# A change to a kernel

A Trainium2 kernel in raw Bass. Each change is traced through the code before it is run; then its result is given, and at the end why.

## The inputs

From the reference program:

~~~python
kernel_name = 'mk_macaron_d1_jaxref_r8_57dfd8'
~~~

The reference program's inputs, by name, type and shape:

~~~text
L0_attn_hidden_states: float32 [4, 1024, 128]
L0_attn_Wq: float32 [128, 128]
L0_attn_bq: float32 [128]
L0_attn_Wk: float32 [128, 128]
L0_attn_bk: float32 [128]
L0_attn_Wv: float32 [128, 128]
L0_attn_bv: float32 [128]
L0_attn_Wo: float32 [128, 128]
L0_attn_bo: float32 [128]
L0_ffn_gate_w: float32 [8, 128]
L0_ffn_w_gate: float32 [8, 512, 128]
L0_ffn_w_up: float32 [8, 512, 128]
L0_ffn_w_down: float32 [8, 128, 512]
~~~

## The kernel

This version passes the check below. Parts that the changes do not touch are left out, as marked.

~~~python
import numpy as np
import concourse.bass as bass
from concourse import mybir
from concourse.alu_op_type import AluOpType as ALU
from contextlib import ExitStack
F32 = mybir.dt.float32
BF16 = mybir.dt.bfloat16
I32 = mybir.dt.int32
ACT = mybir.ActivationFunctionType
AX = mybir.AxisListType
B, N, D = 4, 1024, 128
E, I = 8, 512
CAP = N // E * 2
H, HD = 16, 8
P = 128
CH = N // P
T = B * CH
# ... lines 18 to 20 left out
QW = N // 4
EPS = 1e-5
def ffn_phase(nc, tag, src, acc, zd, w, consts, X, mv, first):
    ctx = ExitStack()
    with ctx:
        def sb(name, shape, dt):
            return ctx.enter_context(nc.sbuf_tensor(f"{tag}_{name}", shape, dt))
        def pb(name, shape, dt=F32):
            return ctx.enter_context(nc.psum_tensor(f"{tag}_{name}", shape, dt))
        def sem(name):
            return ctx.enter_context(nc.semaphore(f"{tag}_{name}"))
        ident = sb("ident", [P, P], F32)
        identb = sb("identb", [P, P], BF16)
        same_row = sb("same_row", [P, P], BF16)
        earlier = sb("earlier", [P, P], BF16)
        slots = sb("slots", [P, CAP], BF16)
        gate_t = sb("gate_t", [P, E], F32)
        ones = sb("ones", [P, QW], F32)
        Z = sb("Z", [P, T, D], F32)
        ZT = sb("ZT", [P, T * P], F32)
# ... lines 41 to 80 left out
        half = sb("half", [P, CH * B, E], F32)
# ... lines 82 to 90 left out
        xg = [sb(f"xg{i}", [P, B * SH, D], F32) for i in range(2)]
        wg = [sb(f"wg{i}", [P, I], F32) for i in range(2)]
        wu = [sb(f"wu{i}", [P, I], F32) for i in range(2)]
        wd = [sb(f"wd{i}", [P, IC, D], F32) for i in range(2)]
# ... lines 95 to 97 left out
        ye = sb("ye", [P, 2, 4, D], F32)
        pT = [pb(f"pT{i}", [P, 512]) for i in range(2)]
        pG = [pb(f"pG{i}", [P, 512]) for i in range(2)]
        pU = [pb(f"pU{i}", [P, 512]) for i in range(2)]
        pY = [pb("pY", [P, 512]), pT[1]]
        pI = pb("pI", [P, 512])
        s_early = sem("early")
        s_const = sem("const")
        s_x = [sem(f"x{b}") for b in range(B)] if first else None
        s_copy = sem("copy") if first else None
# ... lines 108 to 112 left out
        s_zt = sem("zt")
# ... lines 114 to 128 left out
        s_pick = sem("pick")
# ... lines 130 to 145 left out
        block = ctx.enter_context(nc.Block())
# ... lines 147 to 152 left out
        @block.sync
        def _(sp):
            for b in range(B):
                if first:
                    sp.dma_start(X[:, b * CH:(b + 1) * CH, :], src_v[b]).then_inc(s_x[b], 16)
                if b == 0:
                    sp.dma_start(ident[:, :], consts["ident"]).then_inc(s_early, 16)
# ... lines 160 to 169 left out
            if first:
# ... lines 171 to 178 left out
        @block.gpsimd
        def _(pool):
# ... lines 181 to 185 left out
            def body(e, par, more):
# ... lines 187 to 192 left out
                for n in range(2):
# ... lines 194 to 197 left out
                    for k in range(4):
                        b = 2 * n + k // SH
                        pool.indirect_dma_start(
                            acc, bass.IndirectOffsetOnAxis(idx[par][:, 4 * n + k:4 * n + k + 1], 0),
                            ye[:, n, k, :], None, compute_op=ALU.add
                        ).then_inc(s_scat[b], 16)
            nc.gpsimd.memset(ones[:, :], 1.0).then_inc(s_const, 16)
            nc.gpsimd.memset(halves[:, :, :], 0.5).then_inc(s_const, 16)
            for b in range(B):
                for half_z in s_z:
                    pool.wait_ge(half_z, b + 1)
                pool.dma_start(zd_v[b], Z[:, b * CH:(b + 1) * CH, :]).then_inc(s_scat[b], 16)
# ... lines 210 to 215 left out
            steps = (
                lambda: GP.tensor_tensor(half[:, :, :], affv, halves[:, :, :], ALU.mult),
                lambda: GP.tensor_copy(vals[:, :, :, 2], half[:, :, :]),
                lambda: GP.tensor_tensor(res1[:, :, :], half[:, :, :], vals[:, :, :, 2], ALU.subtract),
# ... lines 220 to 230 left out
            if first:
# ... lines 232 to 235 left out
        @block.scalar
        def _(act):
            for b in range(B + 1):
                if b < B:
# ... lines 240 to 242 left out
                    for t in range(b * CH + 4, (b + 1) * CH):
                        last = nc.scalar.activation(Z[:, t, :], X[:, t, :], ACT.Identity, bias=shift[:, t:t + 1], scale=rstd[:, t:t + 1])
                    last.then_inc(s_z[1], 1)
                for g in (2 * b - 2, 2 * b - 1):
# ... lines 247 to 249 left out
                    nc.scalar.activation(ZT[:, g * 512:(g + 1) * 512], pT[g % 2][:, :], ACT.Copy).then_inc(s_zt, 1)
            act.wait_ge(s_lsub, 1)
            nc.scalar.activation(lexp[:, :, :], lsub[:, :, :], ACT.Exp).then_inc(s_lexp, 1)
            act.wait_ge(s_aff, 1)
            nc.scalar.activation(sd[:, :], rstd[:, :], ACT.Silu)
            def body(e, par, more):
                for u in range(8):
                    if u in (0, 3):
# ... lines 258 to 260 left out
                        nc.scalar.activation(xt[:, n, :], pT[n][:, :], ACT.Copy).then_inc(s_xt, 1)
# ... lines 262 to 264 left out
            act.nop().then_inc(s_xt, 2)
            experts(act, body)
        @block.tensor
        def _(pe):
            pe.wait_ge(s_early, 16 * 2)
            for g in range(T // 4 + 1):
                if g < T // 4:
                    pe.wait_ge(s_z[g % 2], g // 2 + 1)
                    if g >= 2:
                        pe.wait_ge(s_zt, g - 1)
                    for k in range(4):
                        last = nc.tensor.transpose(pT[g % 2][:, k * P:(k + 1) * P], Z[:, 4 * g + k, :], ident[:, :])
                    last.then_inc(s_tr, 1)
                if g >= 1:
                    pe.wait_ge(s_zt, g)
                    for k in range(4 * g - 4, 4 * g):
                        last = nc.tensor.matmul(pG[0][:, k * E:(k + 1) * E], ZT[:, k * P:(k + 1) * P], gate_t[:, :],
# ... lines 282 to 285 left out
            for c in range(CH):
                j = c // 2
                last = nc.tensor.matmul(pG[1][32 * j:32 * j + 32, (c % 2) * P:(c % 2 + 1) * P],
                                        aff[:, c, :, :].rearrange("p b e -> p (b e)"), ident[:, :],
                                        start=True, stop=True, tile_position=(0, 32 * j))
# ... lines 291 to 306 left out
            def compact(e, first=False):
                pe.wait_ge(s_pick, e + (1 if first else 2))
                for b in range(B):
                    pe.wait_ge(s_onehot, 4 * e + b + 1)
                    dst = pU[0] if first and b >= 2 else pI
                    for s in range(SH):
                        for c in range(CH):
                            last = nc.tensor.matmul(dst[:, (b * SH + s) * 5:(b * SH + s + 1) * 5],
                                                    onehot[:, b, c, s * P:(s + 1) * P], valsE[:, c * B + b, :],
                                                    start=(c == 0), stop=(c == CH - 1))
                    if first and b == 1:
                        last.then_inc(s_comp0, 1)
                last.then_inc(s_comp, 1)
            def body(e, par, more):
                def turn_tokens(n):
# ... lines 322 to 325 left out
                    for k in range(4):
                        last = nc.tensor.transpose(pT[n][:, k * P:(k + 1) * P], xg[par][:, 4 * n + k, :], ident[:, :])
# ... lines 328 to 343 left out
                for n in range(2):
                    pe.wait_ge(s_hid, 8 * e + 4 * n + 6)
                    for k in range(4):
                        for i in range(IC):
                            last = nc.tensor.matmul(pY[n][:, k * D:(k + 1) * D], hid[:, n, i, k * P:(k + 1) * P], wd[par][:, i, :],
                                                    start=(i == 0), stop=(i == IC - 1))
                    last.then_inc(s_down, 1)
            pe.nop().then_inc(s_up, 8)
            pe.nop().then_inc(s_xtr, 2)
            pe.nop().then_inc(s_down, 2)
            compact(0, first=True)
            experts(pe, body)
        @block.vector
        def _(dve):
# ... lines 358 to 367 left out
            def deviations(b):
                ts = range(b * CH, (b + 1) * CH)
                bs = slice(b * CH, (b + 1) * CH)
                if first:
                    dve.wait_ge(s_x[b], 16)
                    for t in ts:
                        last = V.bn_stats(stats[:, t, :], X[:, t, :])
# ... lines 375 to 378 left out
                V.tensor_scalar(veps[:, bs], mv[:, bs, 1], EPS, None, ALU.add).then_inc(s_ve, 1)
            for b in range(B):
                bs = slice(b * CH, (b + 1) * CH)
# ... lines 382 to 385 left out
                for t in range(b * CH, b * CH + 4):
                    last = V.tensor_scalar(Z[:, t, :], X[:, t, :], mv[:, t, 0:1], rstd[:, t:t + 1], ALU.subtract, ALU.mult)
# ... lines 388 to 390 left out
            link(V.reduce_max(lmax[:, :], logits, AX.X))
            V.tensor_tensor(lsub[:, :, :], logits, lmax[:, :].unsqueeze(2).to_broadcast([P, T, E]), ALU.subtract).then_inc(s_lsub, 1)
            dve.wait_ge(s_lexp, 1)
            link(V.reduce_sum(lsum[:, :], lexp[:, :, :], AX.X))
# ... lines 395 to 403 left out
            def decide(r, values, out):
                for j in range(3):
                    last = V.tensor_scalar(out[:, j, :], values[:, :], cand[:, j:j + 1].bitcast(F32), None, ALU.is_ge, ALU.add,
# ... lines 407 to 414 left out
                V.reduce_max(step[:, :], held[:, :], AX.X).then_inc(s_dve, 1)
# ... lines 416 to 428 left out
            V.tensor_scalar(gt[:, :], affT[:, :], thr_f, None, ALU.is_gt, ALU.add, accum_out=cgt[:, :])
            V.tensor_scalar(eq[:, :], affT[:, :], thr_f, None, ALU.is_equal, ALU.add, accum_out=ceq[:, :]).then_inc(s_cnt, 1)
            dve.wait_ge(s_tot, ROUNDS + 1)
            V.tensor_scalar(need[:, :], pU[1][:, 0:1], -1.0, float(CAP), ALU.mult, ALU.add)
            link(V.tensor_copy(eqoff[:, :], pY[0][:, 0:1]))
            link(V.tensor_tensor_scan(eqrank[:, :], ones[:, :], eq[:, :], eqoff[:, :], ALU.mult, ALU.add))
            link(V.scalar_tensor_tensor(seleq[:, :], eqrank[:, :], need[:, :], eq[:, :], ALU.is_le, ALU.mult))
            V.scalar_tensor_tensor(sel[:, :], gt[:, :], 1.0, seleq[:, :], ALU.mult, ALU.add,
# ... lines 437 to 439 left out
            link(V.tensor_tensor_scan(rank[:, :], ones[:, :], sel[:, :], seloff[:, :], ALU.mult, ALU.add))
            V.tensor_tensor(slotp[:, :], rank[:, :], sel[:, :], ALU.mult).then_inc(s_slotp, 1)
            dve.wait_ge(s_slotT, 1)
            link(V.tensor_scalar(slotT[:, :, :, :].rearrange("p c b e -> p (c b e)"), pG[0][:, 0:CH * BE], -1.0, None, ALU.add))
            n_link = chain[0]
            def expert_values(e, count):
                V.tensor_copy(slotE[:, :], slotT[:, :, :, :].rearrange("p c b e -> p (c b) e")[:, :, e])
                V.tensor_copy(valsE[:, :, :], vals[:, :, e, :] if isinstance(e, int) else
# ... lines 448 to 454 left out
            def pick(par, ks, bank=pI):
                return V.tensor_copy(picked[par][:, ks, :], bank[:, 5 * ks.start:5 * ks.stop].rearrange("p (k f) -> p k f", f=5))
            def token_numbers(dst, par, ks):
                return V.tensor_tensor(dst[par][:, ks], picked[par][:, ks, 0], picked[par][:, ks, 1], ALU.add)
            every = slice(0, B * SH)
            def body(e, par, more):
                if more:
                    dve.wait_ge(s_comp, e + 2)
                    pick(1 - par, every).then_inc(s_pick, 1)
# ... lines 464 to 468 left out
                elif more == 0:
# ... lines 470 to 481 left out
                V.tensor_tensor(gsum[:, :], picked[par][:, :, 2], picked[par][:, :, 3], ALU.add).then_inc(s_dve, 1)
                dve.wait_ge(s_dve, k + 1)
                V.tensor_tensor(gain[par][:, :], gsum[:, :], picked[par][:, :, 4], ALU.add).then_inc(s_dve, 1)
                dve.wait_ge(s_dve, k + 2)
                for n in range(2):
# ... lines 487 to 489 left out
                    for k in range(4):
                        last = V.tensor_scalar(ye[:, n, k, :], pY[n][:, k * D:(k + 1) * D], gain[par][:, 4 * n + k:4 * n + k + 1],
                                               None, ALU.mult)
                    last.then_inc(s_ye, 1)
            dve.nop().then_inc(s_pick, 1)
            dve.nop().then_inc(s_hid, 2)
            dve.nop().then_inc(s_ye, 1)
# ... lines 497 to 501 left out
            for n, done in ((0, s_comp0), (1, s_comp)):
# ... lines 503 to 505 left out
                ks = slice(4 * n, 4 * n + 4)
                pick(0, ks, (pI, pU[0])[n]).then_inc(s_pick, 1)
# ... lines 508 to 513 left out
def attention_phase(nc, src, out, qk, vp, md, ud, w, consts, X, mv):
    ctx = ExitStack()
    with ctx:
        def sb(name, shape, dt):
            return ctx.enter_context(nc.sbuf_tensor(f"at_{name}", shape, dt))
        def pb(name, shape, dt=F32):
            return ctx.enter_context(nc.psum_tensor(f"at_{name}", shape, dt))
        def sem(name):
            return ctx.enter_context(nc.semaphore(f"at_{name}"))
        ident = sb("ident", [P, P], F32)
        identb = sb("identb", [P, P], BF16)
        turn = sb("turn", [P, P], F32)
        cos = sb("cos", [P, N], F32)
        sin = sb("sin", [P, N], F32)
        wq = sb("wq", [P, 2, D], F32)
        wqT = sb("wqT", [P, 2, D], F32)
        wr = sb("wr", [P, 2, D], F32)
        bq = sb("bq", [P, 2], F32)
        br = sb("br", [P, 2], F32)
        wv = sb("wv", [P, D], F32)
        bv = sb("bv", [P, D], F32)
        wo = sb("wo", [P, D], F32)
        bo = sb("bo", [P, D], F32)
        Z = sb("Z", [P, 2, CH, D], F32)
        ZT = sb("ZT", [P, 2, N], F32)
        stats = sb("stats", [P, T, 6], F32)
        veps = sb("veps", [P, T], F32)
        sd = sb("sd", [P, T], F32)
        rstd = sb("rstd", [P, T], F32)
        shift = sb("shift", [P, T], F32)
# ... lines 544 to 551 stand in the diff
        mx2 = sb("mx2", [P, 3, 4, CH, 2], F32)
        mx = sb("mx", [P, 4, CH], F32)
        ones = sb("ones", [P, 4, CH], F32)
        mres = sb("mres", [P, 4, CH], F32)
        mparts = sb("mparts", [P, 4, 3, CH], BF16)
        mT = sb("mT", [96, P], BF16)
        scratch = Pt[:, :, :, :].rearrange("p a j n -> p (a j) n")
# ... lines 559 to 566 stand in the diff
        s_late = sem("late")
        s_wr = sem("wr")
        s_x = [sem(f"x{b}") for b in range(B)]
        s_ve = sem("ve")
# ... lines 571 to 574 left out
        s_zt = sem("zt")
        s_proj = sem("proj")
        s_turn = sem("turn")
        s_lcos = sem("lcos")
        s_lsin = sem("lsin")
# ... lines 580 to 583 left out
        s_parts = sem("parts")
        s_partst = [sem(f"partst{i}") for i in range(3)]
# ... lines 586 to 589 left out
        s_ld = [sem(f"ld{i}") for i in range(3)]
        s_pool = sem("pool")
        s_z0 = sem("z0")
        s_A = sem("A")
        s_Ar = sem("Ar")
        s_mp = sem("mp")
        s_mx = sem("mx")
        s_rows = sem("rows")
        s_mt = sem("mt")
        s_mT = sem("mT")
        s_md = sem("md")
        s_mrow = [sem(f"mrow{i}") for i in range(3)]
        s_S = sem("S")
        s_exp = sem("exp")
        s_pv = sem("pv")
        s_U = sem("U")
# ... lines 606 to 609 left out
        s_yo = sem("yo")
# ... lines 611 to 613 left out
        out_v = out.rearrange("(b c p) d -> b p c d", c=CH, p=P)
        G = 4
        NQ = B * G
        SCALE = float(HD) ** -0.5
# ... lines 618 to 624 stand in the diff
                for k in range(3):
                    body(i * 3 + k, k, i)
            for q in range(NQ - NQ % 3 - 3, NQ):
# ... lines 628 to 633 stand in the diff
                sp.dma_start(X[:, b * CH:(b + 1) * CH, :], src_v[b]).then_inc(s_x[b], 16)
            load_x(0)
            sp.dma_start(ident[:, :], consts["ident"]).then_inc(s_ident, 16)
            for t, a in ((turn[:, :], consts["turn"]), (wqT[:, :, :], w["wqkT"]), (wq[:, :, :], w["wqk"]), (bq[:, :], w["bqk"])):
                sp.dma_start(t, a).then_inc(s_const, 16)
            load_x(1)
            for t, a in ((cos[:, :], consts["cos"]), (sin[:, :], consts["sin"]), (wv[:, :], w["wv"]),
# ... lines 641 to 644 left out
            sp.dma_start(wo[:, :], w["wo"]).then_inc(s_late, 16)
            sp.dma_start(bo[:, :], w["bo"].partition_broadcast(P)).then_inc(s_late, 16)
            def store_values(b):
                sp.wait_ge(s_vs, 2 * b + 2)
                sp.dma_start(vp[b * G:(b + 1) * G].rearrange("g p f -> p g f"),
                             vst[:, b % 2, :, :, :, :].rearrange("p g c h k -> p g (c h k)")).then_inc(s_vst[b % 2], 16)
            def load(q, k):
# ... lines 652 to 667 stand in the diff
                    for h in range(4):
                        rows = slice(32 * h + 8 * kind, 32 * h + 8 * kind + 8)
                        dst = ud[kind, q, h] if isinstance(q, int) else ud[kind, bass.ds(q, 1), h].rearrange("o d n -> (o d) n")
                        sp.dma_start(dst, U[k][rows, :]).then_inc(s_ust[k], 16)
            for u in range(NU):
# ... lines 673 to 691 stand in the diff
            def body(q, k, i):
                if not isinstance(q, int) or q:
                    store(q - 1, (k - 1) % 3)
                    if before(q, 2):
                        load(q + 2, (k + 2) % 3)
                if before(q, 1):
                    maxima(q + 1, (k + 1) % 3, i)
            body(0, 0, 0)
            with sp.Fori(0, (NQ - 4) // 3) as i:
                for k in (1, 2, 3):
                    body(i * 3 + k, k % 3, i)
            def load_results(b):
                end = min(G * (b + 1), NQ - 1)
# ... lines 705 to 708 left out
                for t, kind in ((num, 0), (den, 1)):
                    sp.dma_start(t[0:32 * (end - G * b), b % 2, :],
                                 ud[kind, b * G:end].rearrange("q h d n -> (q h d) n")).then_inc(s_nd[b % 2], 16)
            def last_group(half):
                cols = slice(half * 512, (half + 1) * 512)
                sp.wait_ge(s_U, 2 * NQ + half)
                for t, kind in ((num, 0), (den, 1)):
                    for h in range(4):
                        sp.dma_start(t[96 + 8 * h:104 + 8 * h, 1, cols],
                                     U[(NQ - 1) % 3][32 * h + 8 * kind:32 * h + 8 * kind + 8, cols]).then_inc(s_nd[1 - half], 16)
            def write_out(b, c0=0, c1=CH):
                sp.wait_ge(s_yo, 2 * b + c1 // 4)
                sp.dma_start(out_v[b][:, c0:c1], X[:, b * CH + c0:b * CH + c1, :]).then_inc(s_out, 16)
            body(NQ - 3, (NQ - 3) % 3, (NQ - 3) // 3)
            load_results(0)
            load_results(1)
            body(NQ - 2, (NQ - 2) % 3, (NQ - 2) // 3)
            body(NQ - 1, (NQ - 1) % 3, (NQ - 1) // 3)
# ... lines 727 to 733 left out
            write_out(B - 1, 4, CH)
            sp.wait_ge(s_out, 16 * (B + 1))
        @block.gpsimd
        def _(pool):
# ... lines 738 to 744 stand in the diff
            def lowest(v):
                pool.wait_ge(s_mid, v + 1)
                GP.tensor_tensor(parts[:, v % 3, 2, :], rest[:, v % 2, :], parts[:, v % 3, 1, :], ALU.subtract).then_inc(s_parts, 1)
            for u in range(NU):
# ... lines 749 to 751 left out
                GP.tensor_tensor(rest[:, u % 2, :], roped[:, u % 4, :], parts[:, u % 3, 0, :], ALU.subtract).then_inc(s_rest, 1)
                if u:
                    lowest(u - 1)
            lowest(NU - 1)
            pool.wait_ge(s_late, 32)
            for b in range(B):
                for c in range(CH):
                    t = b * CH + c
                    last = GP.tensor_tensor(X[:, t, :], X[:, t, :], bo[:, :], ALU.add)
            last.then_inc(s_xb, 1)
            def maxima(q, k):
                pool.wait_ge(s_mx, q + 1)
                pool.wait_ge(s_mt, q + 1)
                GP.tensor_tensor(mparts[:, :, 0, :], mx[:, :, :], ones[:, :, :], ALU.mult).then_inc(s_pool, 1)
                pool.wait_ge(s_pool, 3 * q + 1)
                GP.tensor_tensor(mres[:, :, :], mx[:, :, :], mparts[:, :, 0, :], ALU.subtract).then_inc(s_pool, 1)
                pool.wait_ge(s_pool, 3 * q + 2)
                GP.tensor_tensor(mparts[:, :, 1, :], mres[:, :, :], ones[:, :, :], ALU.mult).then_inc(s_pool, 1)
                pool.wait_ge(s_pool, 3 * q + 3)
                GP.tensor_tensor(mparts[:, :, 2, :], mres[:, :, :], mparts[:, :, 1, :], ALU.subtract).then_inc(s_mp, 1)
            with pool.Fori(0, NQ // 3) as i:
                for k in range(3):
                    maxima(i * 3 + k, k)
            maxima(NQ - 1, 0)
        @block.scalar
        def _(act):
            S = nc.scalar
            def deviation(b):
                act.wait_ge(s_ve, b + 1)
                S.activation(sd[:, b * CH:(b + 1) * CH], veps[:, b * CH:(b + 1) * CH], ACT.Sqrt).then_inc(s_sd, 1)
            def normalise(b):
# ... lines 783 to 785 left out
                for c in range(0 if b else 4, CH):
                    t = b * CH + c
                    last = S.activation(Z[:, b % 2, c, :], X[:, t, :], ACT.Identity, bias=shift[:, t:t + 1], scale=rstd[:, t:t + 1])
                last.then_inc(s_z, 1)
            def turned(b):
                for g in range(2):
# ... lines 792 to 798 stand in the diff
            for b in range(1, B):
                deviation(b)
            normalise(1)
            for u in range(NU + 1):
                b = u // 2
                if u < NU:
                    if u % 2 == 0 and b + 1 < B:
# ... lines 806 to 812 stand in the diff
                    S.activation(parts[:, (u - 1) % 3, 1, :], rest[:, (u - 1) % 2, :], ACT.Copy).then_inc(s_mid, 1)
                if u % 2 == 0 and b + 2 < B:
# ... lines 815 to 821 stand in the diff
            act.nop().then_inc(s_U, 1)
            def result(q, k, i, half):
                act.wait_ge(s_pv, 16 * q + 8 * half + 12)
                act.wait_ge(s_ust[k], 128 * i + 16)
                S.activation(U[k][:, half * 512:(half + 1) * 512], pO[:, :], ACT.Copy).then_inc(s_U, 1)
            def body(q, k, i):
                for s in range(16):
# ... lines 829 to 836 stand in the diff
                            result(q - 1, (k - 1) % 3, i - 1 if k == 0 else i, 1)
                        if s == 9:
                            result(q, k, i, 0)
# ... lines 840 to 846 stand in the diff
                    body(i * 3 + k, k % 3, i + k // 3)
            for q in range(NQ - 3, NQ):
                body(q, q % 3, q // 3)
            result(NQ - 1, (NQ - 1) % 3, (NQ - 1) // 3, 1)
        @block.tensor
        def _(pe):
            M = nc.tensor
            def turn_batch(b):
                for g in range(2):
                    if b or g:
                        pe.wait_ge(s_z, b + 1)
                    else:
                        pe.wait_ge(s_z0, 1)
# ... lines 860 to 871 stand in the diff
                b, op = u // 2, u % 2
                pe.wait_ge(s_zt, 2 * b + 2)
# ... lines 874 to 887 stand in the diff
                for k in range(4):
                    last = M.matmul(pO[:, k * D:(k + 1) * D], ZT[:, b % 2, (4 * op + k) * P:(4 * op + k + 1) * P], wv[:, :],
                                    start=True, stop=True)
                last.then_inc(s_v, 1)
# ... lines 892 to 961 stand in the diff
            def project_out(b, c):
                g = c // 4
                if c == 0:
                    pe.wait_ge(s_ctx, b + 1)
# ... lines 966 to 972 stand in the diff
            body(0, 0, 0)
            with pe.Fori(0, (NQ - 4) // 3) as i:
                for k in (1, 2, 3):
                    body(i * 3 + k, k % 3, i + k // 3)
# ... lines 977 to 983 stand in the diff
                project_out(B - 1, c)
        @block.vector
        def _(dve):
            V = nc.vector
# ... lines 988 to 992 left out
            def moments_of(ts):
                for t in ts:
                    last = V.bn_stats(stats[:, t, :], X[:, t, :])
# ... lines 996 to 999 left out
            def moments(b):
                bs = slice(b * CH, (b + 1) * CH)
                dve.wait_ge(s_x[b], 16)
                link(moments_of(range(b * CH, (b + 1) * CH)))
                V.tensor_scalar(veps[:, bs], mv[:, bs, 1], EPS, None, ALU.add).then_inc(s_ve, 1)
            def scale_and_shift(b):
                bs = slice(b * CH, (b + 1) * CH)
# ... lines 1007 to 1009 left out
            moments(0)
            scale_and_shift(0)
            for t in range(4):
                last = V.tensor_scalar(Z[:, 0, t, :], X[:, t, :], mv[:, t, 0:1], rstd[:, t:t + 1], ALU.subtract, ALU.mult)
# ... lines 1014 to 1021 stand in the diff
            dve.wait_ge(s_const, 16 * NC)
            dve.wait_ge(s_rows, 1)
            half = lambda t: t.rearrange("p (a n) -> p a n", a=2)
            for u in range(NU):
                b, op = u // 2, u % 2
# ... lines 1027 to 1038 stand in the diff
                    dve.wait_ge(s_vst[b % 2], 16)
                for g in range(G):
                    last = V.tensor_tensor(vst[:, b % 2, g, 4 * op:4 * op + 4, :, 0:8],
                                           pO[:, :].rearrange("p (k g h d) -> p g k h d", k=4, g=4, h=4)[:, g],
                                           bv[:, 32 * g:32 * g + 32].rearrange("p (h d) -> p h d", h=4).unsqueeze(1).to_broadcast([P, 4, 4, 8]),
                                           ALU.add)
# ... lines 1045 to 1047 left out
                if u >= 4:
                    dve.wait_ge(s_rest, u - 3)
                V.tensor_tensor(roped[:, u % 4, :], lcos[:, u % 2, :], lsin[:, :], ALU.add).then_inc(s_roped, 1)
                if u < 2:
# ... lines 1052 to 1065 stand in the diff
                for k in range(3):
                    maxima(i * 3 + k, k)
            maxima(NQ - 1, 0)
            def context(b, cols=slice(0, N)):
                link(V.reciprocal(den[:, b % 2, cols], den[:, b % 2, cols]))
                V.tensor_tensor(num[:, b % 2, cols], num[:, b % 2, cols], den[:, b % 2, cols], ALU.mult).then_inc(s_ctx, 1)
# ... lines 1072 to 1078 stand in the diff
            dve.wait_ge(s_xb, 1)
            for g in range(2):
                add_to_x(0, g)
            dve.wait_ge(s_nd[0], 64)
# ... lines 1083 to 1085 left out
            dve.wait_ge(s_yo, 4)
# ... lines 1087 to 1089 left out
            for g in range(2):
                dve.wait_ge(s_nd[1 - g], 192)
                context(B - 1, slice(g * 512, (g + 1) * 512))
                add_to_x(B - 1, g)
                dve.wait_ge(s_yo, 2 * B - 1 + g)
                moments_of(range((2 + g) * CH, (3 + g) * CH))
def constants():
    bf = mybir.dt.np(BF16)
    p = np.arange(P)
    row, quarter = p % BE, p // BE
    same = row[:, None] == row[None, :]
    token = np.zeros((P, CH, B, E, 5), np.float32)
    token[..., 0] = p[:, None, None, None]
# ... lines 1103 to 1115 stand in the diff
        "cos": cos.reshape(P, N),
        "sin": sin.reshape(P, N),
        "turn": turn,
        "same_row": same.astype(bf),
        "earlier": (same & (quarter[:, None] < quarter[None, :])).astype(bf),
        "slots": np.tile(np.arange(CAP), (P, 1)).astype(bf),
# ... lines 1122 to 1128 stand in the diff
    nc = bacc.Bacc("TRN2", target_bir_lowering=False, num_devices=1)
    arrays = {
        "x": inputs["L0_attn_hidden_states"].reshape(B * N, D),
        "gate_t": inputs["L0_ffn_gate_w"].T,
# ... lines 1133 to 1135 left out
        "wqk": np.stack([by_dim(inputs["L0_attn_Wq"]), by_dim(inputs["L0_attn_Wk"])], 1),
        "wqkT": np.stack([by_dim(inputs["L0_attn_Wq"]).T, by_dim(inputs["L0_attn_Wk"]).T], 1),
        "bqk": np.stack([by_dim(inputs["L0_attn_bq"]), by_dim(inputs["L0_attn_bk"])], 1),
        "wv": inputs["L0_attn_Wv"],
        "bv": inputs["L0_attn_bv"],
        "wo": inputs["L0_attn_Wo"],
# ... lines 1142 to 1144 left out
    arrays = {n: np.ascontiguousarray(a) for n, a in arrays.items()}
    t = {n: nc.dram_tensor(f"{n}_dram", a.shape, mybir.dt.from_np(a.dtype), kind="ExternalInput").ap()
         for n, a in arrays.items()}
    out = nc.dram_tensor("out_dram", (B * N, D), F32, kind="ExternalOutput").ap()
    def scratch(name, shape, dt=F32):
        return nc.dram_tensor(name, shape, dt).ap()
    x1, zd = scratch("x1", (B * N, D)), scratch("zd", (B * N, D))
    w = {"gate_t": t["gate_t"], "gate": t["w_gate"], "up": t["w_up"], "down": t["w_down"]}
    with ExitStack() as ctx:
# ... lines 1154 to 1160 stand in the diff
    return r.results[0]["out_dram"].reshape(B, N, D)
~~~

## The check

Each version is built for the chip and then run in the instruction-level simulator with its race detector on. The run must end, and the outputs must be finite and agree with the reference within bounds. A version can fail by a data race, a semaphore race, a deadlock, NaN or inf, wrong values, a read of memory that it has not written, or a refusal by the build. The simulator fills memory that was never written with NaN and refuses most reads of bytes that still belong to an earlier tile. The race detector takes semaphore waits and drains, with what follows from them, as order. Queue order serves between TensorE's matmuls and transposes, except in the row-tile case below; on another engine it does not order a compute instruction's write after an earlier compute instruction's read, whatever the distance. It also counts as data races, when nothing orders them, two engines on one PSUM bank and 32-partition quadrant, reads included; two matmuls from different row tiles of one tiling mode into one bank and quadrant; and two Pool instructions in which different Q7 cores both read or both write the same 16 partitions, the cores being counted from each operand's start partition. A wait on an engine's compute instruction covers its earlier compute instructions. Most reads of SBUF or PSUM bytes last written under another tensor's name are refused, padding included.

## Change 1, to the kernel above

~~~diff
--- before.py
+++ after.py
@@ -544,8 +544,8 @@
         lsin = sb("lsin", [P, N], F32)
         parts = sb("parts", [P, 3, 3, N], BF16)
         vst = sb("vst", [P, 2, 4, CH, 4, 16], F32)
-        Kst = [sb(f"Kst{i}", [P, 4, N], BF16) for i in range(3)]
-        Qst = [sb(f"Qst{i}", [P, 4, N], BF16) for i in range(3)]
+        Kst = [sb(f"Kst{i}", [P, 2, N], BF16) for i in range(3)]
+        Qst = [sb(f"Qst{i}", [P, 2, N], BF16) for i in range(3)]
         Vst = [sb(f"Vst{i}", [P, CH, 4, 16], F32) for i in range(3)]
         Pt = sb("Pt", [P, 4, 2, 1024], F32)
         U = [sb(f"U{i}", [P, N], F32) for i in range(3)]
@@ -559,8 +559,8 @@
         lcos, roped, rest = scratch[:, 0:2, :], scratch[:, 2:6, :], scratch[:, 6:8, :]
         num = sb("num", [P, 2, N], F32)
         den = sb("den", [P, 2, N], F32)
-        pS = [pb(f"pS{i}", [P, 2, 512]) for i in range(2)]
-        pA = [pb(f"pA{i}", [P, 512]) for i in range(3)]
+        pS = pb("pS", [P, 3, 512])
+        pA = [pb(f"pA{i}", [P, 2, 512]) for i in range(2)]
         pO = pb("pO", [P, 512])
         s_ident = sem("ident")
         s_const = sem("const")
@@ -618,7 +618,10 @@
         NU = 2 * B
         NC = 9
         OUT_STEPS = (3, 4, 7, 8, 13, 14)
-        EARLY = 16
+        EARLY = 8
+        TURN = 54
+        ROWS = 51
+        LD = 16 * 19
         block = ctx.enter_context(nc.Block())
         def groups(eng, body):
             with eng.Fori(0, NQ // 3 - 1) as i:
@@ -628,6 +631,8 @@
                 body(q, q % 3, q // 3)
         def before(q, n):
             return not isinstance(q, int) or q + n < NQ
+        def bank_of(k, t):
+            return (65 * k + t + (t >= TURN)) % 3
         @block.sync
         def _(sp):
             def load_x(b):
@@ -652,16 +657,19 @@
                 pick = (lambda a: a[q]) if isinstance(q, int) else (lambda a: a[bass.ds(q, 1)].rearrange("o p f -> (o p) f"))
                 for op, dst, blocks in ((0, Qst[k], ((0, 0, 3), (3, 0, 2), (5, 0, 1))),
                                         (1, Kst[k], ((0, 0, 1), (1, 0, 1), (2, 0, 1), (3, 1, 1), (4, 1, 1), (5, 2, 1)))):
-                    rows = pick(qk[op].rearrange("q k (d h) n -> q (k d) (h n)", h=4))
-                    for block, part, n in blocks:
-                        sp.dma_start(dst[8 * block:8 * (block + n), :, :].rearrange("p h n -> p (h n)"),
-                                     rows[8 * part:8 * (part + n), :]).then_inc(s_ld[k], 16)
+                    for r in range(2):
+                        rows = pick(qk[op][:, r].rearrange("q k (d j) n -> q (k d) (j n)", j=2))
+                        for block, part, n in blocks:
+                            sp.dma_start(dst[64 * r + 8 * block:64 * r + 8 * (block + n), :, :].rearrange("p j n -> p (j n)"),
+                                         rows[8 * part:8 * (part + n), :]).then_inc(s_ld[k], 16)
                 sp.dma_start(Vst[k][:, :, :, :].rearrange("p c h k -> p (c h k)"), pick(vp)).then_inc(s_ld[k], 16)
             def maxima(q, k, i):
                 sp.wait_ge(s_mT, q + 1)
                 sp.dma_start(md, mT[:, :]).then_inc(s_md, 16)
                 sp.wait_ge(s_md, 16 * q + 16)
-                sp.dma_start(Qst[k][64:67, :, :], md.rearrange("(h t c) n -> t h (c n)", h=4, t=3)).then_inc(s_mrow[k], 16)
+                for r in range(2):
+                    sp.dma_start(Qst[k][64 * r + 48:64 * r + ROWS, :, :],
+                                 md.rearrange("(j r t c) n -> r t j (c n)", j=2, r=2, t=3)[r]).then_inc(s_mrow[k], 16)
             def store(q, k):
                 sp.wait_ge(s_U, 2 * q + 3)
                 for kind in range(2):
@@ -673,19 +681,20 @@
                 b, op = u // 2, u % 2
                 sp.wait_ge(s_parts, u + 1)
                 for g in range(G):
-                    sp.dma_start(qk[op, b * G + g].rearrange("k r n -> r k n"),
-                                 parts[32 * g:32 * g + 32, u % 3, :, :]).then_inc(s_partst[u % 3], 16)
+                    for r in range(2):
+                        sp.dma_start(qk[op, b * G + g, r].rearrange("k p n -> p k n"),
+                                     parts[32 * g + 16 * r:32 * g + 16 * r + 16, u % 3, :, :]).then_inc(s_partst[u % 3], 16)
                 if op == 0:
                     store_values(b)
                 if u == 2:
-                    sp.wait_ge(s_rows, 11)
+                    sp.wait_ge(s_rows, 8)
                     for i in range(2):
-                        sp.wait_ge(s_partst[i], 16 * G)
+                        sp.wait_ge(s_partst[i], 32 * G)
                     sp.wait_ge(s_vst[0], 16)
                 if 2 <= u < 5:
                     load(u - 2, u - 2)
             for i in range(3):
-                sp.wait_ge(s_partst[i], 16 * G * ((NU - i + 2) // 3))
+                sp.wait_ge(s_partst[i], 32 * G * ((NU - i + 2) // 3))
             for i in range(2):
                 sp.wait_ge(s_vst[i], 16 * B // 2)
             maxima(0, 0, 0)
@@ -738,7 +747,7 @@
             GP = nc.gpsimd
             rows = [(vst[:, :, :, :, :, :], 1.0), (ones[:, :, :], 1.0)]
             for i in range(3):
-                rows += [(Kst[i][64:P, :, :], -1.0), (Kst[i][32:64, :, :].bitcast(F32), 0.0), (Qst[i][:, :, :].bitcast(F32), 0.0)]
+                rows += [(Kst[i][64 * r + 32:64 * r + 64, :, :], -1.0) for r in range(2)]
             for n, (t, value) in enumerate(rows):
                 GP.memset(t, value).then_inc(s_rows, 1)
                 pool.wait_ge(s_rows, n + 1)
@@ -792,7 +801,7 @@
                     act.wait_ge(s_tr, 2 * b + g + 1)
                     if b >= 2:
                         act.wait_ge(s_v, 2 * b - 2)
-                    S.activation(ZT[:, b % 2, g * 512:(g + 1) * 512], pA[g][:, :], ACT.Copy).then_inc(s_zt, 1)
+                    S.activation(ZT[:, b % 2, g * 512:(g + 1) * 512], pS[:, g, :], ACT.Copy).then_inc(s_zt, 1)
             deviation(0)
             normalise(0)
             turned(0)
@@ -806,7 +815,7 @@
                         turned(b + 1)
                     act.wait_ge(s_roped, u + 1)
                     if u >= 3:
-                        act.wait_ge(s_partst[u % 3], 16 * G * (u // 3))
+                        act.wait_ge(s_partst[u % 3], 32 * G * (u // 3))
                     S.activation(parts[:, u % 3, 0, :], roped[:, u % 4, :], ACT.Copy).then_inc(s_hi, 1)
                 if u:
                     act.wait_ge(s_rest, u)
@@ -815,7 +824,7 @@
                     normalise(b + 2)
             S.activation(sd[:, :], veps[:, :], ACT.Exp)
             act.wait_ge(s_mt, 2)
-            S.activation(mT[:, :], pA[(65 * 1 + 4) % 3][0:96, 0:64].bitcast(BF16), ACT.Copy).then_inc(s_mT, 1)
+            S.activation(mT[:, :], pS[0:96, 2, 0:64].bitcast(BF16), ACT.Copy).then_inc(s_mT, 1)
             act.nop().then_inc(s_exp, 2)
             for k in range(3):
                 act.nop().then_inc(s_ust[k], 16)
@@ -829,8 +838,9 @@
                     for j in range(2):
                         act.wait_ge(s_S, 32 * q + 2 * s + j + 1)
                         act.wait_ge(s_pv, 16 * q + s + 1)
-                        S.activation(Pt[:, s % 4, j, :], pS[j][:, :, :].rearrange("p r n -> p (r n)"), ACT.Exp,
-                                     scale=SCALE).then_inc(s_exp, 1)
+                        for r in range(2):
+                            S.activation(Pt[:, s % 4, j, r * 512:(r + 1) * 512], pS[:, bank_of(k, 4 * s + 2 * j + r), :], ACT.Exp,
+                                         scale=SCALE).then_inc(s_exp, 1)
                         if j:
                             continue
                         if s == 1 and (not isinstance(q, int) or q):
@@ -840,7 +850,7 @@
                         if s == 13 and before(q, 1):
                             act.wait_ge(s_mt, q + 3)
                             act.wait_ge(s_md, 16 * q + 16)
-                            S.activation(mT[:, :], pA[(65 * (k + 2) + 4) % 3][0:96, 0:64].bitcast(BF16), ACT.Copy).then_inc(s_mT, 1)
+                            S.activation(mT[:, :], pS[0:96, (65 * k + TURN) % 3, 0:64].bitcast(BF16), ACT.Copy).then_inc(s_mT, 1)
             body(0, 0, 0)
             with act.Fori(0, (NQ - 4) // 3) as i:
                 for k in (1, 2, 3):
@@ -860,12 +870,12 @@
                     if b:
                         pe.wait_ge(s_zt, 2 * b - 1 + g)
                     for k in range(4):
-                        last = M.transpose(pA[g][:, k * P:(k + 1) * P], Z[:, b % 2, 4 * g + k, :], ident[:, :])
+                        last = M.transpose(pS[:, g, k * P:(k + 1) * P], Z[:, b % 2, 4 * g + k, :], ident[:, :])
                     last.then_inc(s_tr, 1)
             pe.wait_ge(s_const, 16 * NC)
             for op in range(2):
-                M.matmul(pS[1][:, 0, op * D:(op + 1) * D], wqT[:, op, :], turn[:, :], start=True, stop=True)
-            M.matmul(pS[1][:, 1, 0:2], turn[:, :], bq[:, :], start=True, stop=True).then_inc(s_wr, 1)
+                M.matmul(pA[1][:, 0, op * D:(op + 1) * D], wqT[:, op, :], turn[:, :], start=True, stop=True)
+            M.matmul(pA[1][:, 1, 0:2], turn[:, :], bq[:, :], start=True, stop=True).then_inc(s_wr, 1)
             pe.wait_ge(s_ident, 16)
             turn_batch(0)
             for u in range(NU):
@@ -874,14 +884,14 @@
                 if u:
                     pe.wait_ge(s_lcos, u)
                 for a in range(2):
-                    last = M.matmul(pS[0][:, a, :], wq[:, op, :], ZT[:, b % 2, a * 512:(a + 1) * 512], start=True, stop=True)
+                    last = M.matmul(pA[0][:, a, :], wq[:, op, :], ZT[:, b % 2, a * 512:(a + 1) * 512], start=True, stop=True)
                 last.then_inc(s_proj, 1)
                 if u:
                     pe.wait_ge(s_lsin, u)
                 else:
                     pe.wait_ge(s_wr, 2)
                 for a in range(2):
-                    last = M.matmul(pS[1][:, a, :], wr[:, op, :], ZT[:, b % 2, a * 512:(a + 1) * 512], start=True, stop=True)
+                    last = M.matmul(pA[1][:, a, :], wr[:, op, :], ZT[:, b % 2, a * 512:(a + 1) * 512], start=True, stop=True)
                 last.then_inc(s_turn, 1)
                 if u:
                     pe.wait_ge(s_vs, u)
@@ -892,70 +902,67 @@
                 if op == 0 and b + 1 < B:
                     turn_batch(b + 1)
             def piece(q, k, a):
-                h, c, half = a // 16, (a // 2) % 8, a % 2
-                bank = (65 * k + a + (a >= 4)) % 3
-                if a == 6:
-                    pe.wait_ge(s_mT, q) if not isinstance(q, int) or q else None
-                else:
-                    pe.wait_ge(s_Ar, 64 * q + a + (2 if a in (4, 5) else 1))
-                M.matmul(pA[bank][:, :], Qst[k][0:48, h, c * P:(c + 1) * P],
-                         Kst[k][0:48, h, half * 512:(half + 1) * 512], start=True, stop=True).then_inc(s_A, 1)
-            def turn_maxima(q, k):
-                bank = (65 * k + 4) % 3
+                j, c, half = a // 16, (a // 2) % 8, a % 2
+                pe.wait_ge(s_Ar, 32 * q + a + 1)
+                for r in range(2):
+                    last = M.matmul(pA[a % 2][:, r, :], Qst[k][64 * r:64 * r + 48, j, c * P:(c + 1) * P],
+                                    Kst[k][64 * r:64 * r + 48, j, half * 512:(half + 1) * 512], start=True, stop=True)
+                last.then_inc(s_A, 1)
+            def turn_maxima(q, bank):
                 pe.wait_ge(s_mp, q)
-                pe.wait_ge(s_Ar, 64 * q + (5 if not isinstance(q, int) or q < NQ else 3))
-                M.transpose(pA[bank][0:96, 0:64].bitcast(BF16), mparts[:, :, :, :].rearrange("p h t c -> p (h t c)"),
+                M.transpose(pS[0:96, bank, 0:64].bitcast(BF16), mparts[:, :, :, :].rearrange("p h t c -> p (h t c)"),
                             identb[:, :]).then_inc(s_mt, 1)
             pe.wait_ge(s_lcos, NU)
             pe.wait_ge(s_lsin, NU)
             pe.wait_ge(s_vs, NU + 1)
             pe.nop().then_inc(s_mt, 1)
-            pe.wait_ge(s_ld[0], 160)
-            for a in range(64):
+            pe.wait_ge(s_ld[0], LD)
+            for a in range(32):
                 piece(0, 0, a)
-            pe.wait_ge(s_ld[1], 160)
+            pe.wait_ge(s_ld[1], LD)
             for a in range(EARLY):
-                if a == 4:
-                    turn_maxima(1, 1)
+                if a == 2:
+                    turn_maxima(1, 2)
                 piece(1, 1, a)
             pe.nop().then_inc(s_pv, 4)
-            def values(q, k, s):
-                pe.wait_ge(s_exp, 32 * q + 2 * s + 4)
-                if s % 8 == 0:
-                    pe.wait_ge(s_U, 2 * q + s // 8 + 1)
+            def values(q, k, s, a):
+                if a == 0:
+                    pe.wait_ge(s_exp, 64 * q + 4 * s + 6)
+                    if s % 8 == 0:
+                        pe.wait_ge(s_U, 2 * q + s // 8 + 1)
+                cols = slice(256 * a, 256 * a + 256)
                 for h in range(4):
-                    last = M.matmul(pO[32 * h:32 * h + 16, :], Vst[k][:, s % 8, h, :], Pt[:, s % 4, h // 2, (h % 2) * 512:(h % 2 + 1) * 512],
-                                    start=(s % 8 == 0), stop=(s % 8 == 7), tile_position=(0, 32 * h))
-                last.then_inc(s_pv, 1)
+                    last = M.matmul(pO[32 * h:32 * h + 16, cols], Vst[k][:, s % 8, h, :],
+                                    Pt[:, s % 4, h // 2, (h % 2) * 512 + 256 * a:(h % 2) * 512 + 256 * a + 256],
+                                    start=(s % 8 == 0 and a == 0), stop=(s % 8 == 7), tile_position=(0, 32 * h),
+                                    skip_group_check=True)
+                if a:
+                    last.then_inc(s_pv, 1)
             def body(q, k, i):
-                pe.wait_ge(s_mrow[k], 16 * i + 16)
-                ahead = [(q + 1, (k + 1) % 3, a) for a in range(EARLY, 64)] if before(q, 1) else []
+                pe.wait_ge(s_mrow[k], 32 * i + 32)
+                ahead = [(q + 1, (k + 1) % 3, a) for a in range(EARLY, 32)] if before(q, 1) else []
                 if before(q, 2):
                     ahead += [(q + 2, (k + 2) % 3, a) for a in range(EARLY)]
                 for s in range(16):
-                    items = ahead[4 * s:4 * s + 4]
+                    items = ahead[2 * s:2 * s + 2]
                     if s == 12 and items:
-                        pe.wait_ge(s_ld[(k + 2) % 3], (i + (k + 2) // 3) * 160 + 160)
+                        pe.wait_ge(s_ld[(k + 2) % 3], (i + (k + 2) // 3) * LD + LD)
                     for j in range(2):
-                        pe.wait_ge(s_exp, 32 * q + 2 * s + j + 1)
+                        t = 4 * s + 2 * j
+                        pe.wait_ge(s_exp, 64 * q + (t + 2 if t == TURN and before(q, 1) else t + 1))
                         for r in range(2):
-                            last = M.matmul(pS[j][:, r, :], Kst[k][:, 2 * j + r, (s % 8) * P:(s % 8 + 1) * P],
-                                            Qst[k][:, 2 * j + r, (s // 8) * 512:(s // 8 + 1) * 512], start=True, stop=True)
+                            last = M.matmul(pS[:, bank_of(k, t + r), :], Kst[k][64 * r:64 * r + ROWS, j, (s % 8) * P:(s % 8 + 1) * P],
+                                            Qst[k][64 * r:64 * r + ROWS, j, (s // 8) * 512:(s // 8 + 1) * 512], start=True, stop=True)
                         last.then_inc(s_S, 1)
-                        if j == 0:
-                            if s == 13 and before(q, 1):
-                                turn_maxima(q + 2, (k + 2) % 3)
-                            for it in items[0:1]:
-                                piece(*it)
-                            if s >= 2:
-                                values(q, k, s - 2)
-                            elif not isinstance(q, int) or q:
-                                values(q - 1, (k - 1) % 3, 14 + s)
-                            for it in items[1:2]:
-                                piece(*it)
-                        else:
-                            for it in items[2:4]:
-                                piece(*it)
+                        if t + 2 == TURN and before(q, 1):
+                            pe.wait_ge(s_exp, 64 * q + TURN)
+                            turn_maxima(q + 2, (65 * k + TURN) % 3)
+                        for it in items[j:j + 1]:
+                            piece(*it)
+                        if s >= 2:
+                            values(q, k, s - 2, j)
+                        elif not isinstance(q, int) or q:
+                            values(q - 1, (k - 1) % 3, 14 + s, j)
                         if isinstance(q, int) and q == NQ - 1 and s in OUT_STEPS:
                             n = OUT_STEPS.index(s)
                             project_out(n // 2, 4 * (n % 2) + 2 * j)
@@ -966,7 +973,7 @@
                 if b and c % 4 == 0:
                     pe.wait_ge(s_yo, 2 * b + g - 1)
                 for k in (c, c + 1):
-                    last = M.matmul(pA[g][:, k % 4 * D:(k % 4 + 1) * D], num[:, b % 2, k * P:(k + 1) * P], wo[:, :],
+                    last = M.matmul(pA[g][:, 0, k % 4 * D:(k % 4 + 1) * D], num[:, b % 2, k * P:(k + 1) * P], wo[:, :],
                                     start=True, stop=True)
                 if c % 4 == 2:
                     last.then_inc(s_y, 1)
@@ -977,7 +984,8 @@
             for q in range(NQ - 3, NQ):
                 body(q, q % 3, q // 3)
             for s in (14, 15):
-                values(NQ - 1, (NQ - 1) % 3, s)
+                for a in range(2):
+                    values(NQ - 1, (NQ - 1) % 3, s, a)
             for c in range(0, CH, 2):
                 if c == 4:
                     pe.wait_ge(s_ctx, B + 1)
@@ -1014,8 +1022,8 @@
             last.then_inc(s_z0, 1)
             moments(1)
             dve.wait_ge(s_wr, 1)
-            V.tensor_copy(wr[:, :, :].rearrange("p o d -> p (o d)"), pS[1][:, 0, 0:2 * D])
-            V.tensor_copy(br[:, :], pS[1][:, 1, 0:2]).then_inc(s_wr, 1)
+            V.tensor_copy(wr[:, :, :].rearrange("p o d -> p (o d)"), pA[1][:, 0, 0:2 * D])
+            V.tensor_copy(br[:, :], pA[1][:, 1, 0:2]).then_inc(s_wr, 1)
             moments(2)
             scale_and_shift(1)
             moments(3)
@@ -1027,12 +1035,12 @@
                 dve.wait_ge(s_proj, u + 1)
                 if u >= 2:
                     dve.wait_ge(s_roped, u - 1)
-                V.scalar_tensor_tensor(half(lcos[:, u % 2, :]), pS[0][:, :, :], bq[:, op:op + 1], half(cos[:, :]),
+                V.scalar_tensor_tensor(half(lcos[:, u % 2, :]), pA[0][:, :, :], bq[:, op:op + 1], half(cos[:, :]),
                                        ALU.add, ALU.mult).then_inc(s_lcos, 1)
                 dve.wait_ge(s_turn, u + 1)
                 if u:
                     dve.wait_ge(s_roped, u)
-                V.scalar_tensor_tensor(half(lsin[:, :]), pS[1][:, :, :], br[:, op:op + 1], half(sin[:, :]),
+                V.scalar_tensor_tensor(half(lsin[:, :]), pA[1][:, :, :], br[:, op:op + 1], half(sin[:, :]),
                                        ALU.add, ALU.mult).then_inc(s_lsin, 1)
                 dve.wait_ge(s_v, u + 1)
                 if b >= 2:
@@ -1052,14 +1060,13 @@
                     scale_and_shift(u + 2)
             dve.wait_ge(s_vs, NU)
             V.memset(pO[:, :], 0.0).then_inc(s_vs, 1)
-            dve.nop().then_inc(s_Ar, 3)
+            dve.nop().then_inc(s_Ar, 2)
             def maxima(q, k):
-                for a in range(64):
-                    h, c, half = a // 16, (a // 2) % 8, a % 2
-                    bank = (65 * k + a + (a >= 4)) % 3
-                    dve.wait_ge(s_A, 64 * q + a + 1)
-                    V.reduce_max(mx2[:, k, h, c, half:half + 1], pA[bank][:, :], AX.X).then_inc(s_Ar, 1)
-                dve.wait_ge(s_Ar, 64 * q + 67)
+                for a in range(32):
+                    j, c, half = a // 16, (a // 2) % 8, a % 2
+                    dve.wait_ge(s_A, 32 * q + a + 1)
+                    V.reduce_max(mx2[:, k, 2 * j:2 * j + 2, c, half], pA[a % 2][:, :, :], AX.X).then_inc(s_Ar, 1)
+                dve.wait_ge(s_Ar, 32 * q + 34)
                 dve.wait_ge(s_mt, q + 1)
                 V.tensor_tensor(mx[:, :, :], mx2[:, k, :, :, 0], mx2[:, k, :, :, 1], ALU.max).then_inc(s_mx, 1)
             with dve.Fori(0, NQ // 3) as i:
@@ -1072,7 +1079,7 @@
             def add_to_x(b, g):
                 dve.wait_ge(s_y, 2 * b + g + 1)
                 xs = X[:, b * CH + 4 * g:b * CH + 4 * g + 4, :]
-                V.tensor_tensor(xs, xs, pA[g][:, :].rearrange("p (k d) -> p k d", k=4), ALU.add).then_inc(s_yo, 1)
+                V.tensor_tensor(xs, xs, pA[g][:, 0, :].rearrange("p (k d) -> p k d", k=4), ALU.add).then_inc(s_yo, 1)
             for b in range(2):
                 dve.wait_ge(s_nd[b], 32)
                 context(b)
@@ -1103,13 +1110,14 @@
     token[..., 1] = (np.arange(CH) * P)[None, :, None, None] + (np.arange(B) * N)[None, None, :, None]
     n = np.arange(N)
     angle = np.stack([n // 256, n % 256 // 16, n % 16]).astype(np.float32)
-    cos, sin, turn = np.ones((H // 4, HD, 4, N), np.float32), np.zeros((H // 4, HD, 4, N), np.float32), np.zeros((P, P), np.float32)
+    shape = (H // 4, 2, HD, 2, N)
+    cos, sin, turn = np.ones(shape, np.float32), np.zeros(shape, np.float32), np.zeros((P, P), np.float32)
     for k in range(3):
-        cos[:, 2 * k:2 * k + 2] = np.cos(angle[k])
-        sin[:, 2 * k:2 * k + 2] = np.sin(angle[k])
-    first = p[p // 4 % 2 == 0]
-    turn[first + 4, first] = -1.0
-    turn[first, first + 4] = 1.0
+        cos[:, :, 2 * k:2 * k + 2] = np.cos(angle[k])
+        sin[:, :, 2 * k:2 * k + 2] = np.sin(angle[k])
+    first = p[p // 2 % 2 == 0]
+    turn[first + 2, first] = -1.0
+    turn[first, first + 2] = 1.0
     return {
         "ident": np.eye(P, dtype=np.float32),
         "identb": np.eye(P, dtype=np.float32).astype(bf),
@@ -1122,7 +1130,7 @@
         "token_parts": token.reshape(P, CH * B, E, 5).astype(bf),
     }
 def by_dim(a):
-    return a.reshape(*a.shape[:-1], H // 4, 4, HD).swapaxes(-1, -2).reshape(a.shape)
+    return np.moveaxis(a.reshape(*a.shape[:-1], H // 4, 2, 2, HD), -3, -1).reshape(a.shape)
 def kernel(**inputs):
     import concourse.bacc as bacc
     from concourse.bass_utils import run_bass_kernel_spmd
@@ -1154,7 +1162,7 @@
         X = ctx.enter_context(nc.sbuf_tensor("X", [P, T, D], F32))
         mv = ctx.enter_context(nc.sbuf_tensor("mv", [P, T, 2], F32))
         ffn_phase(nc, "f1", t["x"], x1, zd, w, t, X, mv, True)
-        attention_phase(nc, x1, out, scratch("qk", (2, 4 * B, 3, 32, N), BF16), scratch("vp", (4 * B, P, CH * 64)),
+        attention_phase(nc, x1, out, scratch("qk", (2, 4 * B, 2, 3, 16, N), BF16), scratch("vp", (4 * B, P, CH * 64)),
                         scratch("md", (96, P), BF16), scratch("ud", (2, 4 * B, 4, HD, N)), t, t, X, mv)
         ffn_phase(nc, "f2", out, out, zd, w, t, X, mv, False)
     r = run_bass_kernel_spmd(nc, [{f"{n}_dram": a for n, a in arrays.items()}], core_ids=[0])
~~~

### Trace

1. Hunks in order.
 - Kst and Qst shrink to [P,2,N].
 - pS becomes one [P,3,512] tensor; pA becomes two [P,2,512].
 - EARLY is 8; TURN, ROWS and LD are added; `bank_of` is added.
 - `load`, `maxima` and the qk stores on sync are split over r; s_ld, s_mrow, s_partst and s_rows counts change.
 - Pool memsets: only the Kst rows from 32 of each half.
 - Scalar: ZT from pS, mT from pS, one exp per 512-column bank.
 - Tensor: transposes into pS; projections into pA; `piece`, `turn_maxima`, `values` and `body` rewritten; project_out uses pA[g][:,0].
 - Vector: reads move to pA, `maxima` takes 32 steps.
 - Host: cos/sin/turn layout, `by_dim`, qk shape.

2. PSUM space: pS is 3 banks, pA 2×2, pO 1, so 8. SBUF shrinks.

3. Is each Kst/Qst row written before it is read? For each r, Q blocks cover rows 0-47 of the half (0-23, 24-39, 40-47), and K blocks cover 0-47 too. Kst rows 48-50 keep -1.0 from the memset of `64 * r + 32:64 * r + 64`; Qst 48-50 come from md. Scores read `64 * r:64 * r + ROWS`, rows 0-50, and pieces read 0-47. The memset count is 1+1+3·2 = 8, which `sp.wait_ge(s_rows, 8)` matches. Dropping the Qst zeros is harmless.

4. DMA counts. One load is 2·(3+6)+1 = 19, so LD fits. qk stores give G·2 DMAs, 32G, as the three waits say. md gives 2 DMAs, and `32 * i + 32` fits.

5. Does the head order agree? `by_dim` reshapes to (4,2,2,8) and moves the first 2 last, giving g, r, d, j with h = 2j+r. mx2 takes `2 * j:2 * j + 2` with r inside; md uses (j r t c); Pt is indexed h//2, h%2; turn moves by 2, one d step. All agree.

6. Do row tiles clash? In `piece`, r=0 goes to bank 0 and r=1 to bank 1 of pA[a%2], always the same row half per bank. The wait `32 * q + a + 1` with 2 from the nop means reduce a-2 is done. This closes.

7. `values`: `start` only at a == 0 of s%8 == 0. By the Trainium skill's PSUM page, the first matmul's flag clears the written bits of the whole bank in the quadrants it writes, so the a=1 columns find clear bits and overwrite. The quadrants for h are disjoint. The exp wait 64q+4s+6, less the 2 from the nop, is 4s+4 exps, all of step s. Sound.

8. Score banks in a middle trip (q=1, k=1 likewise after adding 65 to the bank number). Take exp index t within q; the nop gives 2, so a wait for 64q+v means indices up to v-3 are read. For t = 4, the wait is t+1 = 5, so indices 0-2 are done. Banks of 4 and 5 were held by 1 and 2. Sound. Between groups, index 63 has 65k+64 and the next has 65(k+1), which keep the sequence; 195 is a multiple of 3, so the wrap holds. With the shift, index 63 uses 65k+65 and the next 0 uses 65k+65 too. Index 0 of the next group therefore reuses the bank of 63.

9. That last point needs correcting in detail: `bank_of(k, 63)` is 65k+63+1 = 65k+64, so the next, 65k+65, follows it. No reuse there.

10. Around TURN with q < 15, k=0: indices 51, 52, 53 hold banks 0, 1, 2. `turn_maxima` waits 64q+54 (indices to 51 read) and takes bank (54)%3 = 0. Then t=54 gets bank 1 and 55 gets bank 2, held by 52 and 53. The wait is t+2 = 56, so indices to 53 are read. At t=56 the bank is 0; the wait 57 covers exp 54, which scalar issues after the mT copy. Sound; the mT copy comes after index 53 on scalar, and PE issues the transpose before needing it, so no cycle.

11. The last trip, q = 15, k=0. `before(15, 1)` is false, so the wait at t=54 is `t + 1`, 64q+55: 53 exps of this group, indices 0-52. But `bank_of` adds `(t >= TURN)` whatever q is. Index 55 gets (55+1)%3 = 2, and index 53 sits in 53%3 = 2. Is the read of 53 ordered before the write of 55 by something else?

12. On PE between the t=52 and t=54 matmuls: `turn_maxima` is skipped and `ahead` is empty. `values(15, 0, 11, 0)` waits 64q+50, which is less; 11%8 is not 0, so no s_U wait. `project_out(2, 0)` (s=13 is OUT_STEPS n=4) waits s_ctx 3 and s_yo 3, posted by vector after batch 2's results, which derive from U of groups 8-11; some of the load and vector lines are left out, but what scalar posts to s_U for q=15 before this is at s=9 at latest. Nothing printed carries exp 53 of the last group. The PE itself waited only for exp 52.

13. So the r=1 matmul of t=54 writes pS bank 2 while scalar's exp of index 53 may still be reading it, both over all partitions. The PSUM page says a TensorE write and a ScalarE read in one bank and quadrant collide. The s_S wait runs from PE to scalar, not back.

14. Other places: initial use of pS banks 0 and 1 follows the s_zt waits; bank 2 is released by the mT copy, ahead of the first exps on scalar. pA is released by s_lcos and s_lsin; project_out's pA use follows s_ctx, posted after vector's maxima. These close.

15. Forecast: counts, shapes and layouts hold, and every group but the last is ordered. In the last group the bank shift at TURN stays while its extra wait is dropped, so an unordered PE write against a scalar read of one PSUM bank is expected. The order is missing on every schedule; wrong values would only be its consequence.

Verdict before the run: it fails with a data race (chance of passing: 7 in 100).

### Result

The version failed with a data race.

~~~text
PsumBankConflict: PSUM bank conflict (core 0): PE WRITE(at_pS) and the earlier Activation READ(at_pS) both use PSUM bank 2, partitions 0-31, and nothing orders them: the earlier instruction is Activation instruction #1228 and engine PE is only synchronized with Activation instructions through #1227.
Prior Instruction I-4486 : ACT Activation out=[dt.float32@at_Pt_set+2560:[[8192, 128], [1, 512]]] in=[dt.float32@at_pS_set+1024:[[1536, 128], [1, 512]], 0, 0.3535533905932738, 0] func=ActivationFunctionType.Exp  update:S[at_exp]++1
Current Instruction I-7580 :  PE Matmult out=[dt.float32@at_pS_set+1024:[[1536, 128], [1, 512]]] in=[dt.bfloat16@at_Qst0_set+132608:[[2048, 51], [1, 512]], dt.bfloat16@at_Kst0_set+132736:[[2048, 51], [1, 128]]] start_tensor_calc=True stop_tensor_calc=True tile_size=(64, 128) tile_position=(64, 0)  update:S[at_S]++1
~~~

## Trying a fix

Steps 11 and 13 found it: PE I-7580, at row tile 64, is index 55 writing bank 2 of `at_pS`; Activation #1228 is the exp of index 53, and PE is ordered only through #1227. The extra count is needed wherever `bank_of` shifts, including the last group.

~~~diff
--- before.py
+++ after.py
@@ -950,5 +950,5 @@
                     for j in range(2):
                         t = 4 * s + 2 * j
-                        pe.wait_ge(s_exp, 64 * q + (t + 2 if t == TURN and before(q, 1) else t + 1))
+                        pe.wait_ge(s_exp, 64 * q + (t + 2 if t == TURN else t + 1))
                         for r in range(2):
                             last = M.matmul(pS[:, bank_of(k, t + r), :], Kst[k][64 * r:64 * r + ROWS, j, (s % 8) * P:(s % 8 + 1) * P],
~~~

At t=54 the last group now waits for 64q+56; less the 2 from the nop, this covers exps 0 to 53, so banks 1 and 2 are free. Those exps need only scores already issued, so no cycle arises. From t=56 the shifted sequence again frees each bank in time. No space or other count changes. The remaining risk is a fault in the closing steps or the second `ffn_phase` that this stop hid. Chance of passing: 91 in 100.

The patched version passed the check.

The run confirms that the longer wait in the last group removes the conflict and that nothing behind it fails this check; the patched version was not run on a chip. The patch cures the fault. It gives up a possible overlap of exp 53 with the r=0 matmul of t=54, which needs only exp 52. "Those exps need only scores already issued" is false: they also wait on `s_pv`, for values already issued.

## Why change 1 failed

The deciding rule, from the Trainium skill's PSUM page and the check, is that two engines may not use one bank and quadrant, one of them writing or both reading, unless something orders the two uses. The page says hardware raises `PSUM_COLLISION` and readers mostly get wrong data, so a run on a chip would be harmed if the two overlap. Before the change, `pS` was two separate tiles, one for each `j`, without a shift, and `32 * q + 2 * s + j + 1` covered the last exp on each.

The trace in hindsight. Steps 11 to 13 decided it, and they hold. Step 8 is false where it says "With the shift, index 63 uses 65k+65": 65k + 63 + 1 gives 65k+64, so "Index 0 of the next group therefore reuses the bank of 63" is false too. Step 9 corrects both. Step 12 rests partly on left-out load and vector lines for the path to `s_ctx` and `s_yo`; the message settles that doubt, since PE was synchronized only through #1227. The patched version differs from the failing one in that wait alone, and its pass fits the trace's finding of no fault elsewhere.

To carry over. When PSUM banks rotate over a group and a shift in the rotation is applied in every group, check that the extra order the shift needs is also given in any group where the work that caused the shift is skipped, or that the shift is left out there.
